# A change to a kernel

A Trainium2 kernel in raw Bass. Each change is traced through the code before it is run; then its result is given, and at the end why.

## The inputs

From the reference program:

~~~python
kernel_name = 'mk_xattn_ffn_d1_seqx_r8_f024b9'
~~~

The reference program's inputs, by name, type and shape:

~~~text
x: float32 [8, 256, 256]
ctx_512: float32 [8, 64, 64]
L0_xattn_Wq: float32 [256, 256]
L0_xattn_Wkv_expand: float32 [512, 64]
L0_xattn_Wout: float32 [256, 256]
L0_ffn_w1: float32 [1024, 256]
L0_ffn_g1: float32 [256]
L0_ffn_w2: float32 [1024, 256]
L0_ffn_g2: float32 [256]
L0_ffn_w3: float32 [256, 1024]
L0_ffn_g3: float32 [1024]
~~~

## The kernel

This version passes the check below. Parts that the changes do not touch are left out, as marked.

~~~python
import concourse.bass as bass
from concourse import mybir
from contextlib import ExitStack
fp32 = mybir.dt.float32
bf16 = mybir.dt.bfloat16
i16 = mybir.dt.int16
ALU = mybir.AluOpType
ACT = mybir.ActivationFunctionType
AX = mybir.AxisListType
P = 128
ROUND = 1.5 * 2.0 ** 23
INT_BIAS = 0x4080
MASKED = -3.0e38
CLIP = 1e-4
def need(engine, semaphore, value):
    if isinstance(value, int) and value <= 0:
        return
    engine.wait_ge(semaphore, value)
def build_program(nc, x_d, ctx_d, wq_d, wkv_d, wout_d, w1_d, g1_d, w2_d, g2_d, w3_d, g3_d, out_d):
    B, S, D = x_d.shape
    SK, L = ctx_d.shape[1:]
    H = w1_d.shape[0]
    NH = 16
    HD = D // NH
    TB = S // P
    DC = D // P
    HC = H // P
    HPC = NH // DC
    PR = HPC // 2
    BD = TB * D
    NT = B * TB
    WN = H * D // P
    BLK = WN // P
    stack = ExitStack()
    with stack:
        def sb(name, shape, dt=fp32):
            return stack.enter_context(nc.sbuf_tensor(name, shape, dt))
        def bank(name, columns=512):
            return stack.enter_context(nc.psum_tensor(name, [P, columns], fp32))
        def sem(name):
            return stack.enter_context(nc.semaphore(name))
# ... lines 42 to 46 left out
        w_in = sb("w_in", [P, 3 * WN])
# ... lines 48 to 92 left out
        wT = sb("wT", [P, 3 * WN], bf16)
        wide = bank("wide", 2048)
        bank4, bank5, bank6, bank7 = bank("bank4"), bank("bank5"), bank("bank6"), bank("bank7")
        halves = (bank6, bank7)
        down_banks, hT_banks = (bank4, bank7), (bank5, bank6)
# ... lines 98 to 118 left out
        tanh_ready, tern_ready, wT_done, wT_ready = map(sem, (
            "tanh_ready", "tern_ready", "wT_done", "wT_ready"))
        AHEAD = 6
        def from_(b, first):
            return not isinstance(b, int) or b >= first
        def late(b):
            return isinstance(b, int) and AHEAD <= b < B
        def live(b):
            return not isinstance(b, int) or b < B
# ... lines 128 to 134 left out
        eps_eps = sb("eps_eps", [P, TB])
        rms_eps = sb("rms_eps", [P, 1])
        fb_a = sb("fb_a", [P, TB])
        m_x = sb("m_x", [P, TB, 2])
        m_ahead = sb("m_ahead", [P, AHEAD * TB * 2])
        rm_x = sb("rm_x", [P, TB, 2])
        qs_x = sb("qs_x", [P, TB, 2])
        dq_x = sb("dq_x", [P, B * TB * 2])
        root_x = sb("root_x", [P, B * TB * 2])
        round_c = sb("round_c", [P, 2])
        q_x = sb("q_x", [P, TB, 2, D])
        xqT = sb("xqT", [P, B * TB, 2 * DC, P], bf16)
        gate = sb("gate", [P, 2, H])
        hh = sb("hh", [P, 2, H])
        sq_junk = sb("sq_junk", [P, 2, H], bf16)
        sum_sq = sb("sum_sq", [P, 2])
        c_h = sb("c_h", [P, 2, H])
        c_max = sb("c_max", [P, 2])
        r_h = sb("r_h", [P, 2])
        ms_h = sb("ms_h", [P, 2])
        bound_x = sb("bound_x", [P, B * TB * 2])
        bound_h = sb("bound_h", [P, 2])
        m_h = sb("m_h", [P, 2])
        rm_h = sb("rm_h", [P, 2])
        qs_h = sb("qs_h", [P, 2])
        dq_h = sb("dq_h", [P, 2])
        q_h = sb("q_h", [P, 2, H])
        hT = sb("hT", [P, 2, HC, P], bf16)
        y = sb("y", [P, 2, D])
        b_bn, b_stats, xc_ready, u_ready, b_ve, b_a, u_max_ready = map(sem, (
            "b_bn", "b_stats", "xc_ready", "u_ready", "b_ve", "b_a", "u_max_ready"))
        um_scaled, mx_ready, m_kept, rmx_ready, qsx_ready, dqx_ready, rootx_ready, boundx_ready = map(sem, (
            "um_scaled", "mx_ready", "m_kept", "rmx_ready", "qsx_ready", "dqx_ready", "rootx_ready", "boundx_ready"))
        qx_ready, xT_done, xqT_ready = map(sem, ("qx_ready", "xT_done", "xqT_ready"))
        up1_done, up2_done, gate_ready, hh_ready, sq_ready, c_ready, cm_ready = map(sem, (
            "up1_done", "up2_done", "gate_ready", "hh_ready", "sq_ready", "c_ready", "cm_ready"))
        bound_ready, w_down_ready, ms_ready, r_ready, mh_ready, rmh_ready, qsh_ready, dqh_ready = map(sem, (
            "bound_ready", "w_down_ready", "ms_ready", "r_ready", "mh_ready", "rmh_ready", "qsh_ready", "dqh_ready"))
        qh_ready, hT_done, hT_ready, down_done, y_ready = map(sem, (
            "qh_ready", "hT_done", "hT_ready", "down_done", "y_ready"))
        stored = (sem("stored_even"), sem("stored_odd"))
        last_c_ready = sem("last_c_ready")
        def low_half(ap):
            return ap.bitcast(bf16).rearrange("p (n two) -> p n two", two=2)[:, :, 0]
        def schedule(engine, slot):
            for T in range(1, 3 * TB):
                slot(T, T % TB, T // TB)
            with engine.Fori(3, B - 2) as j:
                for t in range(TB):
                    slot(TB * j + t, t, j)
            for T in range(NT - 2 * TB, NT + 3):
                slot(T, T % TB, T // TB)
        def live_tile(T):
            return not isinstance(T, int) or 0 <= T < NT
        def last_tile(T):
            return isinstance(T, int) and T == NT - 1
        def tile_cols(b, t, n=D):
            return bass.ds(b * BD + t * D, n)
        with nc.Block() as block:
            @block.sync
            def _(sp):
                def load_x(b0, n):
                    return sp.dma_start(
                        x_sb[:, b0 * BD:(b0 + n) * BD].rearrange("p (n d) -> p n d", d=D),
                        x_d[b0:b0 + n].rearrange("b (t p) d -> p (b t) d", p=P))
# ... lines 200 to 212 left out
                def store(T, t):
                    need(sp, y_ready, T + 1)
                    sp.dma_start(out_d.rearrange("b s d -> (b s) d")[bass.ds(T * P, P), :],
                                 y[:, t, :]).then_inc(stored[t], 16)
# ... lines 217 to 222 left out
            def _(pool):
# ... lines 224 to 227 left out
                g.memset(key_half[:], 1.0).then_inc(ones_set, 1)
                g.memset(neg_half[:], -0.5)
                g.memset(neg_one[:], -1.0)
                g.memset(ln_eps[:], 1e-5)
                g.memset(one_eps[:], 1.0 + 1e-8)
                g.memset(eps_eps[:], 1e-13)
                g.memset(rms_eps[:], 1e-8)
                g.memset(round_c[:, 0:1], ROUND + INT_BIAS)
                g.memset(round_c[:, 1:2], -float(INT_BIAS))
                g.memset(ones[:], 1.0).then_inc(const_set, 1)
                pool.wait_ge(ones_set, 4)
                g.affine_select(out=ident[:], in_=ident[:], compare_op=ALU.is_equal, fill=0.0, base=0,
                                pattern=[[-1, P]], channel_multiplier=1).then_inc(ident_set, 1)
                g.affine_select(out=mask_h[:], in_=mask_h[:], compare_op=ALU.is_ge, fill=MASKED, base=0,
                                pattern=[[0, HPC], [-1, SK]], channel_multiplier=1).then_inc(const_set, 1)
                g.affine_select(out=head_of[:], in_=head_of[:], compare_op=ALU.is_ge, fill=0.0, base=0,
                                pattern=[[-HD, HPC]], channel_multiplier=1).then_inc(ones_set, 1)
                g.affine_select(out=key_half[:, 0:1], in_=key_half[:, 0:1], compare_op=ALU.is_ge, fill=0.0,
                                base=SK - 1, pattern=[[0, 1]], channel_multiplier=-1)
# ... lines 247 to 251 left out
                def norm(b):
                    need(pool, stats_done, b + 1)
                    g.tensor_tensor(out=ln_ve[:], in0=ln_mv[:, :, 1], in1=ln_eps[:], op=ALU.add).then_inc(ve_done, 1)
                    need(pool, ve_done, b + 1)
                    need(pool, n_ready, b)
# ... lines 257 to 261 left out
                def keys(b):
                    need(pool, scores_done, 2 * b)
                    for c in range(1 if isinstance(b, int) and b == 0 else DC):
                        last = g.tensor_tensor(
                            out=k_diag[:, c, :, :],
                            in0=kT[:, c, bass.ds(b * SK, SK)].unsqueeze(1).to_broadcast([P, HPC, SK]),
                            in1=head_of[:].unsqueeze(2).to_broadcast([P, HPC, SK]), op=ALU.mult)
                    last.then_inc(kp_ready, 1)
                def values(b):
                    need(pool, pv_done, b)
                    v = v_all[:].rearrange("p b d -> p (b d)")[:, bass.ds(b * D, D)]
                    g.tensor_tensor(
                        out=v_pair[:], in0=v.rearrange("p (n h d) -> p n h d", h=2, d=HD),
                        in1=key_half[:].unsqueeze(1).unsqueeze(3).to_broadcast([P, 2 * PR, 2, HD]),
                        op=ALU.mult).then_inc(vp_ready, 1)
# ... lines 277 to 286 left out
                def half_sums(b):
                    need(pool, sums_ready, b)
                    for t in range(TB):
                        need(pool, probs_ready, 2 * b + t + 1)
                        e = probs[:, t, :].rearrange("p (n h k) -> p n h k", h=2, k=SK // 2)
                        last = g.tensor_tensor(out=half_sum[:, t, :, :], in0=e[:, :, 0, :], in1=e[:, :, 1, :],
                                               op=ALU.add)
                    last.then_inc(half_ready, 1)
                def factor(b):
                    need(pool, b_stats, b + 1)
                    g.tensor_tensor(out=fb_ve[:], in0=fb_mv[:, :, 1], in1=one_eps[:], op=ALU.mult).then_inc(b_ve, 1)
                    need(pool, b_ve, 2 * b + 1)
                    g.tensor_tensor(out=fb_ve[:], in0=fb_ve[:], in1=eps_eps[:], op=ALU.add).then_inc(b_ve, 1)
                    need(pool, b_ve, 2 * b + 2)
                    need(pool, qsx_ready, b)
# ... lines 302 to 310 left out
                def iteration(j):
                    if from_(j, 2):
                        factor(j - 2)
                    if live(j + 2):
                        keys(j + 2)
                    if live(j + 3):
                        norm(j + 3)
                    if from_(j, 2):
                        scaled(j - 2)
                    if live(j + 1):
                        values(j + 1)
                        half_sums(j + 1)
                def gained(T, t):
                    need(pool, hh_ready, T + 1)
                    g.tensor_tensor(out=c_h[:, t, :], in0=hh[:, t, :], in1=g3b[:], op=ALU.mult).then_inc(c_ready, 1)
                def scales(T, t, b):
                    now, before = slice(t, t + 1), slice(1 - t, 2 - t)
                    if live_tile(T - 1):
                        need(pool, cm_ready, T)
                        need(pool, bound_ready, T)
                    if live_tile(T):
                        need(pool, sq_ready, T + 1)
                        g.tensor_tensor(out=ms_h[:, now], in0=sum_sq[:, now], in1=rms_eps[:],
                                        op=ALU.add).then_inc(ms_ready, 1)
                    if live_tile(T - 1):
                        g.tensor_scalar(m_h[:, before], c_max[:, before], bound_h[:, before], 127.0, ALU.mult,
                                        ALU.max).then_inc(mh_ready, 1)
                    if live_tile(T):
                        need(pool, ms_ready, T + 1)
                        g.tensor_tensor(out=r_h[:, now], in0=ms_h[:, now], in1=neg_half[:, 0:1],
                                        op=ALU.pow).then_inc(r_ready, 1)
                    if live_tile(T - 1):
                        need(pool, mh_ready, T)
                        need(pool, y_ready, T - 2)
                        g.tensor_tensor(out=dq_h[:, before], in0=m_h[:, before], in1=w_down[:],
                                        op=ALU.mult).then_inc(dqh_ready, 1)
                    if live_tile(T):
                        need(pool, r_ready, T + 1)
                        need(pool, boundx_ready, b + 1)
                        g.tensor_tensor(out=bound_h[:, now], in0=r_h[:, now], in1=bound_x[:, bass.ds(2 * T + 1, 1)],
                                        op=ALU.mult).then_inc(bound_ready, 1)
                def slot(T, t, b):
                    if live_tile(T) and not last_tile(T):
                        gained(T, t)
                    if t == 0 and late(b + AHEAD):
                        factor(b + AHEAD)
                        scaled(b + AHEAD)
                    scales(T, t, b)
# ... lines 359 to 373 left out
            def _(pe):
                def transpose(out, in_, n=P):
                    return nc.tensor.matmul(out, in_, ident[0:n, 0:n], is_transpose=True, start=True, stop=True)
                pe.wait_ge(ident_set, 1)
                def square_T(bank_, w):
                    for kc in range(DC):
                        for oc in range(DC):
                            last = transpose(bank_[:, (kc * DC + oc) * P:(kc * DC + oc + 1) * P],
                                             w[:, oc, kc * P:(kc + 1) * P])
                    return last
                def values_of(b):
                    for n in range(2):
                        last = nc.tensor.matmul((bank4 if b % 4 == 0 else bank7)[:, n * D:(n + 1) * D], ctxT[:, b + n, :, :],
                                                wkvT[:, D:2 * D], start=True, stop=True)
                    last.then_inc(v_done, 1)
                def normT(b):
                    need(pe, n_ready, b + 1)
                    for kc in range(DC):
                        for t in range(TB):
                            last = transpose(bank6[:, kc * S + t * P:kc * S + (t + 1) * P],
                                             nrm[:, t, kc * P:(kc + 1) * P])
                    last.then_inc(nT_done, 1)
# ... lines 396 to 418 left out
                def probs_T(b, t):
# ... lines 420 to 422 left out
                    for g in range(2):
                        if t == 0 and g == 1 and isinstance(b, int) and 1 <= b <= 2:
                            pe.wait_ge(wT_ready, 2 * b)
                        if t == 1:
                            need(pe, pT_ready, 4 * b + g + 1)
# ... lines 428 to 449 left out
                def project(b):
                    need(pe, attnT_ready, b + 1)
                    for t in range(TB):
                        for c in range(DC):
                            last = nc.tensor.matmul(bank4[:, t * D:(t + 1) * D], attnT[:, c, t * P:(t + 1) * P],
                                                    woutT[:, c, :], start=(c == 0), stop=(c == DC - 1))
                    last.then_inc(wo_done, 1)
                def weights_T(i, half):
                    need(pe, tern_ready, i + 1)
                    if half == 0:
                        need(pe, pT_ready, 4 * i + 4)
                    else:
                        need(pe, wT_ready, 2 * i + 1)
                    for n in range(BLK // 2):
                        block = half * BLK // 2 + n
                        last = nc.tensor.matmul(bank7[:].bitcast(bf16)[:, n * P:(n + 1) * P],
                                                w_tern[:, block * P:(block + 1) * P], ident_h[:],
                                                is_transpose=True, start=True, stop=True)
                    last.then_inc(wT_done, 1)
                def keep_warm(n):
                    for _ in range(n):
                        nc.tensor.matmul(wide[:, 1536:1536 + P], ones[:], ones[:], start=True, stop=True)
                pe.wait_ge(const_set, 1)
                keep_warm(4)
                pe.wait_ge(wq_ld, 16)
                square_T(bank7, wq_in).then_inc(wqT_done, 1)
                keep_warm(5)
                normT(0)
                pe.wait_ge(ctx_ld, 16)
# ... lines 479 to 504 left out
                def transposed(bank_, q, n):
                    return nc.tensor.matmul(bank_[:].bitcast(bf16)[:, n * P:(n + 1) * P], low_half(q), ident_h[:],
                                            is_transpose=True, start=True, stop=True)
# ... lines 508 to 515 left out
                def iteration(j, i=None):
                    first = isinstance(j, int) and j == 0
                    if live(j + 1):
                        scores(j + 1)
                    if first:
                        pe.wait_ge(inv_ready, 1)
                        normT(2)
                        pe.wait_ge(v_set, 4)
                    probs_T(j, 0)
                    if from_(j, 3):
                        need(pe, rT_ready, j)
                        tokens_T(j - 3, bank5)
                    if first:
                        pe.wait_ge(wout_ld, 16)
                        square_T(bank5, wout_in).then_inc(woutT_done, 1)
                    else:
                        project(j - 1)
                    probs_T(j, 1)
                    if first:
                        pe.wait_ge(woutT_set, 1)
                    if from_(j, 3):
                        need(pe, xqT_ready, j - 2)
                    if live(j + 2):
                        query(j + 2)
                    if i is not None:
                        weights_T(i, 0)
                    weigh(j)
                    recip_T(j)
                    if i is not None:
                        weights_T(i, 1)
                    if live(j + 3):
                        normT(j + 3)
                pe.wait_ge(abs_done, 3)
                nc.tensor.matmul(bank6[:, 0:3], ones[:], abs_sum[:], start=True, stop=True).then_inc(wsum_done, 1)
                for j in range(3):
                    iteration(j, j)
                pe.wait_ge(wT_ready, 6)
                with pe.Fori(3, 5) as j:
                    iteration(j)
                iteration(5)
                iteration(6)
                def xqT_cols(T, n):
                    return xqT[:].rearrange("p t n k -> p (t n k)")[:, bass.ds((T * 2 * DC + n) * P, P)]
                def up(T, t, b, w):
                    if w == 0:
                        need(pe, xqT_ready, b + 1)
                        need(pe, gate_ready, T)
                    else:
                        need(pe, hh_ready, T)
                    w_cols = wT[:, w * WN:(w + 1) * WN].rearrange("p (n c k) -> p n c k", c=DC, k=P)
                    for n in range(H // 512):
                        for c in range(DC):
                            last = nc.tensor.matmul(wide[:, (w * 2 + n) * 512:(w * 2 + n + 1) * 512],
                                                    xqT_cols(T, w * DC + c), w_cols[:, 4 * n:4 * n + 4, c, :],
                                                    start=(c == 0), stop=(c == DC - 1))
                    last.then_inc((up1_done, up2_done)[w], 1)
                def hidden_T(T, t):
                    need(pe, qh_ready, T + 1)
                    need(pe, hT_ready, T - 1)
                    for n in range(HC):
                        last = transposed(hT_banks[t], q_h[:, t, n * P:(n + 1) * P], n)
                    last.then_inc(hT_done, 1)
                def down(T, t):
                    need(pe, hT_ready, T + 1)
                    if isinstance(T, int) and T in (1, 3):
                        pe.wait_ge(xqT_ready, AHEAD + 1 + T // 2)
                    need(pe, y_ready, T - 1)
                    w_cols = wT[:, 2 * WN:3 * WN].rearrange("p (o n k) -> p n o k", o=DC, k=P)
                    for n in range(HC):
                        last = nc.tensor.matmul(down_banks[t][:, 0:D], hT[:, t, n, :], w_cols[:, n, :, :],
                                                start=(n == 0), stop=(n == HC - 1))
                    last.then_inc(down_done, 1)
                def slot(T, t, b):
                    if live_tile(T + 1):
                        up(T + 1, 1 - t, b + t, 1)
                    if live_tile(T + 2):
                        up(T + 2, t, b + 1, 0)
                    if live_tile(T - 2):
                        down(T - 2, t)
                    if live_tile(T - 1):
                        hidden_T(T - 1, 1 - t)
                    if t == 0 and late(b + AHEAD - 1) and b > 0:
                        need(pe, y_ready, 2 * (b - 1))
                        tokens_T(b + AHEAD - 1, bank7)
                need(pe, shifted, 2 * B)
                up(0, 0, 0, 0)
# ... lines 602 to 615 left out
            def _(act):
                a = nc.scalar
                def normalise(b):
                    need(act, nb_done, 2 * b + 2)
                    need(act, nT_done, b)
                    for t in range(TB):
                        last = a.activation(nrm[:, t, :], x_sb[:, tile_cols(b, t)], ACT.Identity,
                                            scale=ln_rstd[:, t:t + 1], bias=ln_nb[:, t:t + 1])
                    last.then_inc(n_ready, 1)
                def norm_T_copy(b):
                    need(act, nT_done, b + 1)
                    a.copy(nT[:].rearrange("p c s -> p (c s)"), bank6[:]).then_inc(nT_ready, 1)
                def query_copy(b):
                    need(act, q_done, b + 1)
                    need(act, scores_done, 2 * b)
                    a.copy(qT[:].rearrange("p c s -> p (c s)"), bank5[:]).then_inc(qT_ready, 1)
                def probs_T_copy(b, t):
                    for g in range(2):
                        need(act, pT_done, 4 * b + 2 * t + g + 1)
                        a.copy(probsT[:, g * PR:(g + 1) * PR, t * P:(t + 1) * P],
                               halves[g][:].rearrange("p (n s) -> p n s", s=P)).then_inc(pT_ready, 1)
                def recip_widen(b):
                    need(act, recip_ready, b + 1)
                    a.copy(recip_w[:].rearrange("p t (n d) -> p (t n) d", d=HD),
                           recip[:].rearrange("p t n -> p (t n)").unsqueeze(2).to_broadcast(
                               [P, TB * NH, HD])).then_inc(recip_wide, 1)
                def recip_T_copy(b):
                    need(act, rT_done, b + 1)
                    a.copy(recipT[:].rearrange("p c s -> p (c s)"), bank5[:]).then_inc(rT_ready, 1)
                def exponentials(b, t):
                    need(act, shifted, 2 * b + t + 1)
                    a.activation(probs[:, t, :], probs[:, t, :], ACT.Exp).then_inc(probs_ready, 1)
                def abs_sums(i):
                    a.activation(wT[:, bass.ds(i * WN, WN)], w_in[:, bass.ds(i * WN, WN)], ACT.Abs,
                                 accum_out=abs_sum[:, bass.ds(i, 1)]).then_inc(abs_done, 1)
                def weight_tanh(i):
                    a.activation(w_tanh[:], w_in[:, bass.ds(i * WN, WN)], ACT.Tanh,
                                 scale=w_inv[:, bass.ds(i, 1)]).then_inc(tanh_ready, 1)
                act.dma_start(wq_in[:], wq_d.rearrange("(n p) l -> p n l", p=P)).then_inc(wq_ld, 16)
                normalise(0)
                norm_T_copy(0)
                query_copy(0)
                act.wait_ge(kT_done, 1)
                a.copy(kT[:, 1, :], wide[:, 1536:2048]).then_inc(kT_set, 1)
                for i in range(3):
                    if i == 2:
                        normalise(1)
                        norm_T_copy(1)
                    act.wait_ge(w_ld[i], 16)
                    abs_sums(i)
                query_copy(1)
                for n, bank_ in ((4, bank4), (6, bank7)):
                    act.wait_ge(v_done, n // 2 + 1)
                    a.copy(v_all[:, n:n + 2, :].rearrange("p b d -> p (b d)"), bank_[:]).then_inc(v_set, 1)
                exponentials(0, 0)
                exponentials(0, 1)
                normalise(2)
                def quantise(b):
                    need(act, u_ready, b + 1)
                    need(act, qsx_ready, b + 1)
                    need(act, xT_done, b)
                    for t in range(TB):
                        for w in range(2):
                            last = a.activation(q_x[:, t, w, :], u[:, t, w, :], ACT.Identity,
                                                scale=qs_x[:, t, w:w + 1], bias=round_c[:, 0:1])
                        last.then_inc(qx_ready, 1)
                def tokens_T_copy(b, bank_):
                    need(act, xT_done, b + 1)
                    n = TB * 2 * DC * P
                    a.activation(xqT[:].rearrange("p t n k -> p (t n k)")[:, bass.ds(b * n, n)], bank_[:].bitcast(i16),
                                 ACT.Identity, bias=round_c[:, 1:2]).then_inc(xqT_ready, 1)
                def iteration(j, meanwhile=None):
                    if from_(j, 1):
                        recip_T_copy(j - 1)
                    if live(j + 2):
                        norm_T_copy(j + 2)
                    if from_(j, 3):
                        quantise(j - 3)
                    if meanwhile is not None:
                        meanwhile()
                    recip_widen(j)
                    probs_T_copy(j, 0)
                    if isinstance(j, int) and j == 0:
                        act.wait_ge(woutT_done, 1)
                        a.copy(woutT[:].rearrange("p c s -> p (c s)"), bank5[:]).then_inc(woutT_set, 1)
                    if from_(j, 3):
                        tokens_T_copy(j - 3, bank5)
                    probs_T_copy(j, 1)
                    if live(j + 3):
                        normalise(j + 3)
                    if isinstance(j, int) and j == B - 3:
                        act.wait_ge(ln_in, 1)
                        a.activation(w_ln[:], w_ln[:], ACT.Ln).then_inc(ln_out, 1)
                    if live(j + 2):
                        query_copy(j + 2)
                    if live(j + 1):
                        exponentials(j + 1, 0)
                        exponentials(j + 1, 1)
                act.wait_ge(const_set, 3)
                act.wait_ge(inv_ready, 1)
                for j in range(3):
                    iteration(j, lambda: weight_tanh(j))
# ... lines 718 to 720 left out
                def silu(T, t, b):
                    need(act, up1_done, T + 1)
                    need(act, dqx_ready, b + 1)
                    a.activation(gate[:, t, :], wide[:, 0:H], ACT.Silu,
                                 scale=dq_x[:, bass.ds(2 * T, 1)]).then_inc(gate_ready, 1)
                def square(T, t, b):
                    need(act, hh_ready, T + 1)
                    need(act, rootx_ready, b + 1)
                    a.activation(sq_junk[:, t, :], hh[:, t, :], ACT.Square, scale=root_x[:, bass.ds(2 * T + 1, 1)],
                                 accum_out=sum_sq[:, t:t + 1]).then_inc(sq_ready, 1)
                def hidden_T_copy(T, t):
                    need(act, hT_done, T + 1)
                    a.activation(hT[:, t, :, :].rearrange("p n k -> p (n k)"), hT_banks[t][:].bitcast(i16), ACT.Identity,
                                 bias=round_c[:, 1:2]).then_inc(hT_ready, 1)
                def slot(T, t, b):
                    if live_tile(T + 1):
                        silu(T + 1, 1 - t, b + t)
                    if live_tile(T):
                        square(T, t, b)
                    if t == 0 and late(b + AHEAD - 1) and b > 0:
                        quantise(b + AHEAD - 1)
                    if t == 1 and late(b + AHEAD - 1) and b > 0:
                        tokens_T_copy(b + AHEAD - 1, bank7)
                    if live_tile(T - 2):
                        hidden_T_copy(T - 2, t)
                recip_T_copy(5)
                quantise(3)
                recip_widen(6)
                probs_T_copy(6, 0)
                tokens_T_copy(3, bank5)
                probs_T_copy(6, 1)
                exponentials(7, 0)
                recip_T_copy(6)
                exponentials(7, 1)
# ... lines 755 to 767 left out
            def _(dve):
                v = nc.vector
                def measure(b):
                    need(dve, stats_done, b)
                    need(dve, nb_done, 2 * b)
                    for t in range(TB):
                        v.bn_stats(ln_bn[:, t, :], x_sb[:, tile_cols(b, t)]).then_inc(bn_done, 1)
                    need(dve, bn_done, 2 * b + 2)
                def aggregate(b):
                    for t in range(TB):
                        last = v.bn_aggr(ln_mv[:, t, :], ln_bn[:, t, :])
                    last.then_inc(stats_done, 1)
                def by_head(ap, t):
                    return ap[:].rearrange("p (t n k) -> p t n k", t=TB, k=SK)[:, t, :, :]
                def maximum(b, t):
                    need(dve, scores_done, 2 * b + t + 1)
                    v.tensor_reduce(out=row_max[:, t, :], in_=by_head(wide, t), op=ALU.max,
                                    axis=AX.X).then_inc(max_ready, 1)
                def shift(b, t):
                    need(dve, max_ready, 2 * b + t + 1)
                    need(dve, pT_done, 4 * b - 2 + 2 * t if not isinstance(b, int) or b else 0)
                    v.tensor_tensor(probs[:, t, :].rearrange("p (n k) -> p n k", k=SK), by_head(wide, t),
                                    row_max[:, t, :].unsqueeze(2).to_broadcast([P, NH, SK]),
                                    ALU.subtract).then_inc(shifted, 1)
                def sums(b):
                    need(dve, half_ready, b + 1)
                    v.tensor_reduce(out=row_sum[:], in_=half_sum[:], op=ALU.add, axis=AX.X).then_inc(sums_ready, 1)
                    need(dve, sums_ready, b + 1)
                    need(dve, recip_wide, b)
                    v.reciprocal(recip[:], row_sum[:]).then_inc(recip_ready, 1)
                def divide(b):
                    need(dve, pv_done, b + 1)
                    need(dve, rT_ready, b + 1)
                    v.tensor_tensor(attnT[:].rearrange("p c s -> p (c s)"), bank4[:],
                                    recipT[:].rearrange("p c s -> p (c s)"), ALU.mult).then_inc(attnT_ready, 1)
                def residual(b):
                    need(dve, wo_done, b + 1)
                    cols = bass.ds(b * BD, BD)
                    v.tensor_tensor(x_sb[:, cols], bank4[:], x_sb[:, cols], ALU.add).then_inc(bank4_free, 1)
                def ternary(i):
                    need(dve, tanh_ready, i + 1)
                    v.tensor_scalar(w_tern[:], w_tanh[:], ROUND, ROUND, ALU.add, ALU.subtract).then_inc(tern_ready, 1)
                def weights_T_copy(i, half):
                    need(dve, wT_done, 2 * i + half + 1)
                    v.tensor_copy(wT[:, (2 * i + half) * (WN // 2):(2 * i + half + 1) * (WN // 2)],
                                  bank7[:].bitcast(bf16)).then_inc(wT_ready, 1)
                dve.wait_ge(ident_set, 1)
                v.tensor_copy(ident_h[:], ident[:]).then_inc(cast_set, 1)
# ... lines 816 to 832 left out
                def values_copy(b, n):
                    dve.wait_ge(v_done, n)
                    v.tensor_copy(v_all[:, b:b + 2, :].rearrange("p b d -> p (b d)"),
                                  (bank4 if b % 4 == 0 else bank7)[:]).then_inc(v_set, 1)
                values_copy(0, 1)
                values_copy(2, 2)
# ... lines 839 to 849 left out
                def step(instruction):
                    steps[0] += 1
                    instruction.then_inc(ws_step, 1)
                    dve.wait_ge(ws_step, steps[0])
# ... lines 854 to 859 left out
                def measure_sum(b):
                    for t in range(TB):
                        v.bn_stats(fb_bn[:, t, :], x_sb[:, tile_cols(b, t)]).then_inc(b_bn, 1)
                    need(dve, b_bn, 2 * b + 2)
                def aggregate_sum(b):
                    for t in range(TB):
                        last = v.bn_aggr(fb_mv[:, t, :], fb_bn[:, t, :])
                    last.then_inc(b_stats, 1)
                def centre(b):
                    need(dve, b_stats, b + 1)
                    for t in range(TB):
                        last = v.tensor_scalar(xc[:, t, :], x_sb[:, tile_cols(b, t)], fb_mv[:, t, 0:1], None,
                                               ALU.subtract)
                    last.then_inc(xc_ready, 1)
                def token_max(b):
                    need(dve, u_ready, b + 1)
                    v.tensor_reduce(out=u_max[:], in_=u[:], op=ALU.max, axis=AX.X,
                                    apply_absolute_value=True).then_inc(u_max_ready, 1)
                def scales_1(b):
                    need(dve, b_a, b + 1)
                    need(dve, u_max_ready, b + 1)
                    v.tensor_tensor(m_x[:], u_max[:], fb_a[:].unsqueeze(2).to_broadcast([P, TB, 2]),
                                    ALU.mult).then_inc(um_scaled, 1)
                def scales_2(b):
                    need(dve, um_scaled, b + 1)
                    v.tensor_scalar(m_x[:], m_x[:], CLIP, None, ALU.max).then_inc(mx_ready, 1)
                def scales_3(b):
                    need(dve, mx_ready, b + 1)
                    v.reciprocal(rm_x[:], m_x[:]).then_inc(rmx_ready, 1)
                    if late(b):
                        product_scales(b, 1, m_x[:])
                    else:
                        v.tensor_copy(m_ahead[:, bass.ds(b * 2 * TB, 2 * TB)],
                                      m_x[:].rearrange("p t w -> p (t w)")).then_inc(m_kept, 1)
                def scales_4(b):
                    need(dve, rmx_ready, b + 1)
                    need(dve, qx_ready, 2 * b)
                    v.scalar_tensor_tensor(out=qs_x[:], in0=rm_x[:], scalar=127.0,
                                           in1=fb_a[:].unsqueeze(2).to_broadcast([P, TB, 2]), op0=ALU.mult,
                                           op1=ALU.mult).then_inc(qsx_ready, 1)
                    if late(b):
                        root_scales(b, 1)
                def product_scales(b, n, m):
                    v.tensor_tensor(dq_x[:, b * 2 * TB:(b + n) * 2 * TB].rearrange("p (t w) -> p t w", w=2), m,
                                    w_ath[:, 0:2].unsqueeze(1).to_broadcast([P, n * TB, 2]),
                                    ALU.mult).then_inc(dqx_ready, n)
                def kept_product_scales(b, n):
                    dve.wait_ge(m_kept, b + n)
                    product_scales(b, n, m_ahead[:, b * 2 * TB:(b + n) * 2 * TB].rearrange("p (t w) -> p t w", w=2))
                def root_scales(b, n):
                    cols = slice(b * 2 * TB, (b + n) * 2 * TB)
                    need(dve, dqx_ready, b + n)
                    v.tensor_scalar(root_x[:, cols], dq_x[:, cols], float(H) ** -0.5, None,
                                    ALU.mult).then_inc(rootx_ready, n)
                    v.tensor_scalar(bound_x[:, cols], dq_x[:, cols], 127 / CLIP, None,
                                    ALU.mult).then_inc(boundx_ready, n)
                def iteration(j, i=None):
                    front = from_(j, 2)
                    sums(j)
                    if from_(j, 1):
                        divide(j - 1)
                    if live(j + 3):
                        measure(j + 3)
                    maximum(j + 1, 0)
                    if i is not None:
                        ternary(i)
                    if live(j + 3):
                        aggregate(j + 3)
                    if from_(j, 1):
                        residual(j - 1)
                    maximum(j + 1, 1)
                    if from_(j, 1):
                        need(dve, bank4_free, j + 1)
                    shift(j + 1, 0)
                    shift(j + 1, 1)
                    if i is not None:
                        weights_T_copy(i, 0)
                    if isinstance(j, int) and j == B - 2:
                        divide(j)
                    if from_(j, 1):
                        measure_sum(j - 1)
                    if i == 2:
                        weights_T_copy(i, 1)
                    if front:
                        token_max(j - 2)
                        scales_1(j - 2)
                    if from_(j, 1) and not front and i is None:
                        need(dve, b_bn, 2)
                    if from_(j, 1):
                        aggregate_sum(j - 1)
                    if front:
                        scales_2(j - 2)
                    if from_(j, 1):
                        centre(j - 1)
                    if front:
                        scales_3(j - 2)
                    if i is not None and i < 2:
                        weights_T_copy(i, 1)
                    if front:
                        scales_4(j - 2)
                def log_branch():
                    dve.wait_ge(ln_out, 1)
                    step(v.tensor_scalar(log, w_ln[:], 0.5, None, ALU.mult))
                    step(v.tensor_tensor(diff, poly, log, ALU.subtract))
                    step(v.tensor_tensor(diff, diff, small, ALU.mult))
                    step(v.tensor_tensor(w_ath[:], log, diff, ALU.add))
                    v.tensor_scalar(w_ath[:], w_ath[:], 1.0 / 127, None, ALU.mult).then_inc(ath_ready, 1)
                    dve.wait_ge(ath_ready, 1)
                    v.tensor_scalar(w_down[:], w_ath[:, 2:3], CLIP / 127, None, ALU.mult).then_inc(w_down_ready, 1)
                step(v.tensor_tensor(sq, w_s[:], w_s[:], ALU.mult))
                step(v.tensor_scalar(poly, sq, 1.0 / 13, None, ALU.mult))
                for n in (11, 9, 7, 5, 3):
                    step(v.scalar_tensor_tensor(out=poly, in0=poly, scalar=1.0 / n, in1=sq, op0=ALU.add, op1=ALU.mult))
                step(v.scalar_tensor_tensor(out=poly, in0=poly, scalar=1.0, in1=w_s[:], op0=ALU.add, op1=ALU.mult))
                step(v.tensor_scalar(one_minus, w_s[:], -1.0, 1.0, ALU.mult, ALU.add))
                step(v.reciprocal(one_minus, one_minus))
                step(v.tensor_scalar(small, w_s[:], 0.25, None, ALU.is_lt))
                v.scalar_tensor_tensor(out=w_ln[:], in0=w_s[:], scalar=1.0, in1=one_minus, op0=ALU.add,
                                       op1=ALU.mult).then_inc(ln_in, 1)
                iteration(0, 0)
                iteration(1, 1)
                iteration(2, 2)
                with dve.Fori(3, 5) as j:
                    iteration(j)
                iteration(5)
                log_branch()
                kept_product_scales(0, 4)
                iteration(6)
                def gated(T, t):
                    need(dve, gate_ready, T + 1)
                    need(dve, up2_done, T + 1)
                    v.tensor_tensor(hh[:, t, :], gate[:, t, :], wide[:, H:2 * H], ALU.mult).then_inc(hh_ready, 1)
                def gained(T, t):
                    need(dve, hh_ready, T + 1)
                    v.tensor_tensor(c_h[:, t, :], hh[:, t, :], g3b[:], ALU.mult).then_inc(last_c_ready, 1)
                def quantise_hidden(T, t):
                    need(dve, qsh_ready, T + 1)
                    need(dve, hT_done, T - 1)
                    v.tensor_scalar(q_h[:, t, :], c_h[:, t, :], qs_h[:, t:t + 1], ROUND + INT_BIAS, ALU.mult,
                                    ALU.add).then_inc(qh_ready, 1)
                def hidden_max(T, t):
                    if last_tile(T):
                        dve.wait_ge(last_c_ready, 1)
                    else:
                        need(dve, c_ready, T + 1)
                    v.tensor_reduce(out=c_max[:, t:t + 1], in_=c_h[:, t, :], op=ALU.max, axis=AX.X,
                                    apply_absolute_value=True).then_inc(cm_ready, 1)
                def hidden_recip(T, t):
                    need(dve, cm_ready, T + 1)
                    v.reciprocal(rm_h[:, t:t + 1], c_max[:, t:t + 1]).then_inc(rmh_ready, 1)
                def hidden_scale(T, t):
                    one = slice(t, t + 1)
                    need(dve, rmh_ready, T + 1)
                    need(dve, bound_ready, T + 1)
                    v.tensor_scalar(qs_h[:, one], rm_h[:, one], 127.0, bound_h[:, one], ALU.mult, ALU.min).then_inc(qsh_ready, 1)
                def finish(T, t, b):
                    need(dve, down_done, T + 1)
                    need(dve, dqh_ready, T + 1)
                    need(dve, stored[t], 16 * b)
                    v.scalar_tensor_tensor(out=y[:, t, :], in0=down_banks[t][:, 0:D], scalar=dq_h[:, t:t + 1],
                                           in1=x_sb[:, bass.ds(T * D, D)], op0=ALU.mult,
                                           op1=ALU.add).then_inc(y_ready, 1)
                def slot(T, t, b):
                    front, measured = t == 1 and late(b + AHEAD), t == 0 and late(b + AHEAD) and T > 0
                    a = b + AHEAD
                    if live_tile(T) and not (isinstance(T, int) and T == 0):
                        gated(T, t)
                    if last_tile(T):
                        gained(T, t)
                    if live_tile(T - 1):
                        hidden_max(T - 1, 1 - t)
                    if front:
                        token_max(a)
                    if measured:
                        measure_sum(a)
                    if live_tile(T - 3):
                        finish(T - 3, 1 - t, b - 2 + t)
                    if front:
                        scales_1(a)
                    if measured:
                        aggregate_sum(a)
                    if front:
                        scales_2(a)
                    if measured:
                        centre(a)
                    if live_tile(T - 1):
                        hidden_recip(T - 1, 1 - t)
                    if front:
                        scales_3(a)
                    if live_tile(T - 1):
                        hidden_scale(T - 1, 1 - t)
                        quantise_hidden(T - 1, 1 - t)
                    if front:
                        scales_4(a)
                sums(7)
                residual(6)
                root_scales(0, 4)
                gated(0, 0)
                need(dve, bank4_free, 8)
                measure_sum(6)
                token_max(5)
                divide(7)
# ... lines 1062 to 1073 left out
_INS = ["x", "ctx_512", "L0_xattn_Wq", "L0_xattn_Wkv_expand", "L0_xattn_Wout", "L0_ffn_w1", "L0_ffn_g1",
        "L0_ffn_w2", "L0_ffn_g2", "L0_ffn_w3", "L0_ffn_g3"]
def kernel(**inputs):
# ... lines 1077 to 1081 left out
    for name in _INS:
        a = np.ascontiguousarray(inputs[name])
        arrays[f"in_{name}"] = a
        args.append(nc.dram_tensor(f"in_{name}", a.shape, mybir.dt.from_np(a.dtype), kind="ExternalInput").ap())
    out = nc.dram_tensor("out", inputs["x"].shape, fp32, kind="ExternalOutput").ap()
# ... lines 1087 to 1090 left out
~~~

## The check

Each version is built for the chip and then run in the instruction-level simulator with its race detector on. The run must end, and the outputs must be finite and agree with the reference within bounds. A version can fail by a data race, a semaphore race, a deadlock, NaN or inf, wrong values, a read of memory that it has not written, or a refusal by the build. The simulator fills memory that was never written with NaN and refuses most reads of bytes that still belong to an earlier tile.

## Change 1, to the kernel above

~~~diff
--- before.py
+++ after.py
@@ -4,6 +4,7 @@
 fp32 = mybir.dt.float32
 bf16 = mybir.dt.bfloat16
 i16 = mybir.dt.int16
+fp16 = mybir.dt.float16
 ALU = mybir.AluOpType
 ACT = mybir.ActivationFunctionType
 AX = mybir.AxisListType
@@ -11,6 +12,8 @@
 ROUND = 1.5 * 2.0 ** 23
 INT_BIAS = 0x4080
 MASKED = -3.0e38
+HALF_BIAS = 0x6480
+HALF_ZERO = 1152.0
 CLIP = 1e-4
 def need(engine, semaphore, value):
     if isinstance(value, int) and value <= 0:
@@ -141,10 +144,10 @@
         qs_x = sb("qs_x", [P, TB, 2])
         dq_x = sb("dq_x", [P, B * TB * 2])
         root_x = sb("root_x", [P, B * TB * 2])
-        round_c = sb("round_c", [P, 2])
+        round_c = sb("round_c", [P, 3])
         q_x = sb("q_x", [P, TB, 2, D])
         xqT = sb("xqT", [P, B * TB, 2 * DC, P], bf16)
-        gate = sb("gate", [P, 2, H])
+        gate = w_in[:, 0:2 * H].rearrange("p (t h) -> p t h", t=2)
         hh = sb("hh", [P, 2, H])
         sq_junk = sb("sq_junk", [P, 2, H], bf16)
         sum_sq = sb("sum_sq", [P, 2])
@@ -159,7 +162,10 @@
         qs_h = sb("qs_h", [P, 2])
         dq_h = sb("dq_h", [P, 2])
         q_h = sb("q_h", [P, 2, H])
-        hT = sb("hT", [P, 2, HC, P], bf16)
+        hT = sb("hT", [P, 2, HC, P], fp16)
+        ones_h = sb("ones_h", [P, P], fp16)
+        offset_h = sb("offset_h", [P, P], fp16)
+        w_col = sb("w_col", [P, D], fp16)
         y = sb("y", [P, 2, D])
         b_bn, b_stats, xc_ready, u_ready, b_ve, b_a, u_max_ready = map(sem, (
             "b_bn", "b_stats", "xc_ready", "u_ready", "b_ve", "b_a", "u_max_ready"))
@@ -174,6 +180,7 @@
             "qh_ready", "hT_done", "hT_ready", "down_done", "y_ready"))
         stored = (sem("stored_even"), sem("stored_odd"))
         last_c_ready = sem("last_c_ready")
+        half_set, col_done, col_ready = map(sem, ("half_set", "col_done", "col_ready"))
         def low_half(ap):
             return ap.bitcast(bf16).rearrange("p (n two) -> p n two", two=2)[:, :, 0]
         def schedule(engine, slot):
@@ -234,6 +241,9 @@
                 g.memset(rms_eps[:], 1e-8)
                 g.memset(round_c[:, 0:1], ROUND + INT_BIAS)
                 g.memset(round_c[:, 1:2], -float(INT_BIAS))
+                g.memset(round_c[:, 2:3], ROUND + HALF_BIAS)
+                g.memset(ones_h[:], 1.0)
+                g.memset(offset_h[:], -HALF_ZERO / P).then_inc(half_set, 1)
                 g.memset(ones[:], 1.0).then_inc(const_set, 1)
                 pool.wait_ge(ones_set, 4)
                 g.affine_select(out=ident[:], in_=ident[:], compare_op=ALU.is_equal, fill=0.0, base=0,
@@ -322,6 +332,7 @@
                         half_sums(j + 1)
                 def gained(T, t):
                     need(pool, hh_ready, T + 1)
+                    need(pool, qh_ready, T - 1)
                     g.tensor_tensor(out=c_h[:, t, :], in0=hh[:, t, :], in1=g3b[:], op=ALU.mult).then_inc(c_ready, 1)
                 def scales(T, t, b):
                     now, before = slice(t, t + 1), slice(1 - t, 2 - t)
@@ -466,6 +477,14 @@
                                                 w_tern[:, block * P:(block + 1) * P], ident_h[:],
                                                 is_transpose=True, start=True, stop=True)
                     last.then_inc(wT_done, 1)
+                def column_sums():
+                    pe.wait_ge(wT_ready, 6)
+                    pe.wait_ge(half_set, 1)
+                    w_cols = wT[:, 2 * WN:3 * WN].rearrange("p (o n k) -> p n o k", o=DC, k=P)
+                    for n in range(HC):
+                        last = nc.tensor.matmul(bank7[:, 0:D], ones_h[:], w_cols[:, n, :, :],
+                                                start=(n == 0), stop=(n == HC - 1))
+                    last.then_inc(col_done, 1)
                 def keep_warm(n):
                     for _ in range(n):
                         nc.tensor.matmul(wide[:, 1536:1536 + P], ones[:], ones[:], start=True, stop=True)
@@ -549,7 +568,8 @@
                 nc.tensor.matmul(bank6[:, 0:3], ones[:], abs_sum[:], start=True, stop=True).then_inc(wsum_done, 1)
                 for j in range(3):
                     iteration(j, j)
-                pe.wait_ge(wT_ready, 6)
+                column_sums()
+                pe.wait_ge(col_ready, 1)
                 with pe.Fori(3, 5) as j:
                     iteration(j)
                 iteration(5)
@@ -582,9 +602,10 @@
                     need(pe, y_ready, T - 1)
                     w_cols = wT[:, 2 * WN:3 * WN].rearrange("p (o n k) -> p n o k", o=DC, k=P)
                     for n in range(HC):
-                        last = nc.tensor.matmul(down_banks[t][:, 0:D], hT[:, t, n, :], w_cols[:, n, :, :],
-                                                start=(n == 0), stop=(n == HC - 1))
-                    last.then_inc(down_done, 1)
+                        nc.tensor.matmul(down_banks[t][:, 0:D], hT[:, t, n, :], w_cols[:, n, :, :],
+                                         start=(n == 0), stop=False)
+                    nc.tensor.matmul(down_banks[t][:, 0:D], offset_h[:], w_col[:],
+                                     start=False, stop=True).then_inc(down_done, 1)
                 def slot(T, t, b):
                     if live_tile(T + 1):
                         up(T + 1, 1 - t, b + t, 1)
@@ -728,10 +749,11 @@
                     need(act, rootx_ready, b + 1)
                     a.activation(sq_junk[:, t, :], hh[:, t, :], ACT.Square, scale=root_x[:, bass.ds(2 * T + 1, 1)],
                                  accum_out=sum_sq[:, t:t + 1]).then_inc(sq_ready, 1)
-                def hidden_T_copy(T, t):
-                    need(act, hT_done, T + 1)
-                    a.activation(hT[:, t, :, :].rearrange("p n k -> p (n k)"), hT_banks[t][:].bitcast(i16), ACT.Identity,
-                                 bias=round_c[:, 1:2]).then_inc(hT_ready, 1)
+                def quantise_hidden(T, t):
+                    need(act, qsh_ready, T + 1)
+                    need(act, hT_done, T - 1)
+                    a.activation(q_h[:, t, :], c_h[:, t, :], ACT.Identity, scale=qs_h[:, t:t + 1],
+                                 bias=round_c[:, 2:3]).then_inc(qh_ready, 1)
                 def slot(T, t, b):
                     if live_tile(T + 1):
                         silu(T + 1, 1 - t, b + t)
@@ -741,8 +763,8 @@
                         quantise(b + AHEAD - 1)
                     if t == 1 and late(b + AHEAD - 1) and b > 0:
                         tokens_T_copy(b + AHEAD - 1, bank7)
-                    if live_tile(T - 2):
-                        hidden_T_copy(T - 2, t)
+                    if live_tile(T - 1):
+                        quantise_hidden(T - 1, 1 - t)
                 recip_T_copy(5)
                 quantise(3)
                 recip_widen(6)
@@ -957,6 +979,9 @@
                         weights_T_copy(i, 1)
                     if front:
                         scales_4(j - 2)
+                def column_sums_copy():
+                    dve.wait_ge(col_done, 1)
+                    v.tensor_copy(w_col[:], bank7[:, 0:D]).then_inc(col_ready, 1)
                 def log_branch():
                     dve.wait_ge(ln_out, 1)
                     step(v.tensor_scalar(log, w_ln[:], 0.5, None, ALU.mult))
@@ -979,6 +1004,7 @@
                 iteration(0, 0)
                 iteration(1, 1)
                 iteration(2, 2)
+                column_sums_copy()
                 with dve.Fori(3, 5) as j:
                     iteration(j)
                 iteration(5)
@@ -991,12 +1017,13 @@
                     v.tensor_tensor(hh[:, t, :], gate[:, t, :], wide[:, H:2 * H], ALU.mult).then_inc(hh_ready, 1)
                 def gained(T, t):
                     need(dve, hh_ready, T + 1)
+                    need(dve, qh_ready, T - 1)
                     v.tensor_tensor(c_h[:, t, :], hh[:, t, :], g3b[:], ALU.mult).then_inc(last_c_ready, 1)
-                def quantise_hidden(T, t):
-                    need(dve, qsh_ready, T + 1)
-                    need(dve, hT_done, T - 1)
-                    v.tensor_scalar(q_h[:, t, :], c_h[:, t, :], qs_h[:, t:t + 1], ROUND + INT_BIAS, ALU.mult,
-                                    ALU.add).then_inc(qh_ready, 1)
+                def hidden_T_copy(T, t):
+                    need(dve, hT_done, T + 1)
+                    need(dve, down_done, T - 1)
+                    v.tensor_copy(hT[:, t, :, :].rearrange("p n k -> p (n k)").bitcast(fp32),
+                                  hT_banks[t][:]).then_inc(hT_ready, 1)
                 def hidden_max(T, t):
                     if last_tile(T):
                         dve.wait_ge(last_c_ready, 1)
@@ -1032,8 +1059,11 @@
                         token_max(a)
                     if measured:
                         measure_sum(a)
-                    if live_tile(T - 3):
-                        finish(T - 3, 1 - t, b - 2 + t)
+                    if live_tile(T - 1):
+                        hidden_recip(T - 1, 1 - t)
+                        hidden_scale(T - 1, 1 - t)
+                    if live_tile(T - 2):
+                        hidden_T_copy(T - 2, t)
                     if front:
                         scales_1(a)
                     if measured:
@@ -1042,14 +1072,10 @@
                         scales_2(a)
                     if measured:
                         centre(a)
-                    if live_tile(T - 1):
-                        hidden_recip(T - 1, 1 - t)
+                    if live_tile(T - 3):
+                        finish(T - 3, 1 - t, b - 2 + t)
                     if front:
                         scales_3(a)
-                    if live_tile(T - 1):
-                        hidden_scale(T - 1, 1 - t)
-                        quantise_hidden(T - 1, 1 - t)
-                    if front:
                         scales_4(a)
                 sums(7)
                 residual(6)
~~~

### Trace

1. The diff, in order.
 - `fp16`, `HALF_BIAS = 0x6480` and `HALF_ZERO = 1152.0` are added.
 - `round_c` grows to 3 columns. `gate` becomes a view of `w_in[:, 0:2 * H]`.
 - `hT` becomes fp16. New buffers are `ones_h`, `offset_h` and `w_col`; new semaphores are `half_set`, `col_done` and `col_ready`.
 - Pool: three memsets; `gained` also waits `qh_ready` T-1.
 - PE: `column_sums` into bank7 after iteration 2; a ninth matmul ends `down`.
 - ACT: `hidden_T_copy` goes out, `quantise_hidden` comes in.
 - DVE: the reverse swap; `column_sums_copy` after iteration 2; DVE `gained` waits `qh_ready`; the slot is reordered.

2. Sizes. A bank holds 512 fp32. `weights_T_copy` moves WN/2 bf16 elements from one whole bank, so WN = 2048. The two `t*D` pieces of bank4 give D = 256, hence H = 1024, HC = 8, TB = 2. B = 8 and NT = 16. `w_in` has 6144 fp32 columns and `gate` takes 2048 of them. SBUF use falls by 8 KiB and grows by about 1 KiB, so space closes.

3. Does the number trick hold? ROUND has bits 0x4B400000 and spacing 1, so ROUND + 0x6480 + q carries 0x6480 + q in its low half. In fp16, 0x6480 is 1024 + 128 = 1152 with spacing 1 up to 2048. With |q| ≤ 127 the values run from 1025 to 1279, all exact. ACT adds with an fp32 affine and one rounding, as the Trainium skill's ScalarE page states, so rounding to an integer holds.

4. The transpose moves 16-bit patterns with `ident_h`, at unit step and in even count. The new copy reads `hT_banks[t][:]` as 512 fp32 and writes `hT[:, t]` bitcast to fp32, 1024 fp16 = 512 words. Words like 0x64806480 are finite normal fp32, so an fp32 to fp32 copy preserves them.

5. Correction term. `ones_h` against `w_cols` over 8 blocks puts each column's sum on all 128 partitions. The weights are ternary, so |sum| ≤ 1024, exact in fp16. `offset_h` is -1152/128 = -9; 128 partitions times -9 times the sum gives -1152 times the sum. Partial sums stay below 1279·1024, about 1.3 million, exact in fp32. The group has `start` on n == 0 only and `stop` on the ninth matmul, and bank4 or bank7 holds one group at a time. An fp16 stationary with a bf16 moving operand is a new mix; both are 2-byte and the Trainium skill does not say they must match. This remains a small build risk.

6. Who writes the new bytes before reading? `round_c[:, 2:3]` is set before the `const_set` memset, and ACT runs `act.wait_ge(const_set, 3)`. `ones_h` and `offset_h` precede `half_set`, which PE awaits; Pool memsets have the same partition ownership per core. `w_col` is covered by `pe.wait_ge(col_ready, 1)`.

7. Is `gate` over `w_in` a race? Printed readers of `w_in` are `abs_sums` and `weight_tanh`, on ACT. `weight_tanh(2)` increments `tanh_ready`, then DVE `ternary`, PE `weights_T`, `wT_ready` 6, then `up`, then `up1_done`, which `silu` awaits. The chain is ordered. Lines 48 to 92, which could hold another view of `w_in`, are left out.

8. Bank7 for `column_sums`. `wT_ready` 6 means `weights_T_copy(2, 1)` has read bank7; `weights_T(2, 0)` awaited `pT_ready` 12, so the probability copies of iteration 2 are done. The next writer, `probs_T(3, 0)`, follows the `col_ready` wait. Could that wait deadlock? DVE reaches the copy after iteration 2, which needs `scores(3)`, `project(1)`, `probs_T(2, 1)`, all from PE iteration 2, and Pool's `scaled(0)`. Pool before that needs `scores_done` 8 in `keys(4)`, met by `scores(3)`, and `stats_done` 6 from DVE `aggregate(5)`. No printed wait reaches PE iteration 3; `scaled` and `factor` are partly left out.

9. `c_h` now has its last reader on ACT. `gained(T)` waits `qh_ready` T-1, so quantising of T-2 is complete. For T = 2 that is 1; for T = 7, 6. DVE `gained(15)` waits 14, covering tile 13. `qs_h[t]` is overwritten in `hidden_scale(T)`, which follows `hidden_max(T)`, which waits `c_ready` T+1; that passed through the same `qh_ready` T-1. Closed.

10. `q_h` writes wait `hT_done` T-1, so `hidden_T(T-2)` has read the slot. `hT` writes wait `down_done` T-1, so `down(T-2)` has finished. `hidden_T(T)` waits `hT_ready` T-1 before rewriting bank5 or bank6.

11. The old `hT_ready` came from ACT, whose order also covered `tokens_T_copy(…, bank7)`. Is that lost for `down` in bank7? `down(1)` has `xqT_ready` 7 and `down(3)` has 8, which are the tokens copies of b = 6 and 7. `tokens_T(7)` waits `y_ready` 2, so `finish(1)` has read bank7. Explicit waits carry it.

12. Other orders from the removed DVE quantise: `hh[t]` is rewritten by `gated(T)`; slot T-1 held `hidden_max(T-2)` (`c_ready`) and `hidden_scale(T-2)` (`bound_ready`, after `sq_ready`), so both readers are done. `bound_h` is rewritten after `hh_ready` or `sq_ready` of T+2, after DVE `hidden_scale(T)` in slot T+1.

13. Deadlock by slot. In slot T, DVE scales T-1 (needs Pool slot T-1), then ACT quantises T-1, then PE `hidden_T(T-1)`. DVE `hidden_T_copy(T-2)` needs PE slot T-1 and `down(T-4)`; PE `down(T-2)` in slot T needs that copy. `finish(T-3)` needs `down(T-3)` of PE slot T-1. Pool `gained(T)` needs ACT slot T-1.
 - Slot 1: hidden_scale(0), quantise tile 0, `hidden_T(0)`.
 - Slot 2: the copy of tile 0 precedes `aggregate_sum(7)`, which feeds Pool's `factor(7)`; neither the copy nor `hidden_scale(1)` needs Pool past slot 1.
 - Slot 4: `tokens_T(7)` needs `finish(1)`, fed by `down(1)` of slot 3, which needs ACT slot 3's tokens copy, placed before its quantise.
 - Slots 16 to 18: quantise 15, copy and down 15, finish 15. No cycle.

14. `scales_3` and `scales_4` now stand together; `scales_4` still waits `rmx_ready`. `hidden_recip` and `hidden_scale` keep `cm_ready` and `rmh_ready`. Each new semaphore has one producer, and the moved `qh_ready` and `hT_ready` each keep one producing engine.

15. Weighing: no failure was found. The riskiest new access is the rewrite of `c_h` under ACT's read, closed by `need(pool, qh_ready, T - 1)`. Residual risks are the mixed fp16/bf16 operands and unseen views of `w_in`. The forecast is a pass.

Verdict before the run: it passes the check (chance of passing: 83 in 100).

### Result

The version passed the check. It also gave the right result on a Trainium2 chip.

## Why change 1 passed

A near version was refused by the build:

~~~text
AssertionError: ran out of SBUF while allocating tensor y (dt.float32[128, 2, 256]); need 2048B, have 1472B (base=227872, top=229344)
  line 1113, in kernel: build_program(nc, *args, out)
  line 169, in build_program: y = sb("y", [P, 2, D])
  line 40, in sb: return stack.enter_context(nc.sbuf_tensor(name, shape, dt))
~~~

From that version to this one:

~~~diff
--- before.py
+++ after.py
@@ -148,5 +148,5 @@
         q_x = sb("q_x", [P, TB, 2, D])
         xqT = sb("xqT", [P, B * TB, 2 * DC, P], bf16)
-        gate = sb("gate", [P, 2, H])
+        gate = w_in[:, 0:2 * H].rearrange("p (t h) -> p t h", t=2)
         hh = sb("hh", [P, 2, H])
         sq_junk = sb("sq_junk", [P, 2, H], bf16)
~~~

The place where this change could most easily break is SBUF space. It adds `ones_h` (256 bytes per partition), `offset_h` (256) and `w_col` (512), and one 4-byte column of `round_c`: 1028 bytes before any padding.

The near version keeps `gate = sb("gate", [P, 2, H])`, which is 2·1024·4 = 8192 bytes. Its build stops at `y = sb("y", [P, 2, D])`: `y` needs 2048 bytes and 1472 are left (229344 - 227872), so 576 are missing. Without the 1028 added bytes `y` would have fitted, which agrees with the starting kernel building.

The line that keeps it right is `gate = w_in[:, 0:2 * H].rearrange("p (t h) -> p t h", t=2)`. It allocates nothing and so returns 8192 bytes, far more than the shortfall. The rule, that the allocations must end by the top address, comes from the message.

The view is safe in the printed code. Columns 0 to 2047 are weight 0, last read in print by `weight_tanh(0)` on ACT. `silu` writes `gate` after `up1_done`. That follows PE's wait for `wT_ready` 6, and hence `ternary` and all three `tanh_ready` increments. The passing run agrees.

The trace in hindsight. The forecast was right. Step 2 decided it: 8 KiB out, about 1 KiB in; step 7 showed that the freed columns are dead before `silu` writes them. No step's conclusion is false. Step 9's statement that `hidden_max(T)` waits `c_ready` T+1 does not hold for tile 15: there it waits `last_c_ready`, which DVE's `gained` raises after its own `qh_ready` wait.

Step 2 compared growth only and formed no total; the near version's message now supplies one. In step 12 the `bound_h` order rests on DVE issue order; the stronger closing is `need(pool, qh_ready, T - 1)`, since that count implies `qsh_ready`. Pool's `gained` skips tile 15; there ACT's `square(15)`, whose `sq_ready` Pool awaits, follows `quantise_hidden(13)`, which waits `qsh_ready` 14.

The pass settles two doubts: the fp16 stationary with a bf16 moving operand builds, and no unseen view of `w_in` harmed the run. Steps 7 and 8 leaned on left-out lines (views of `w_in`; `factor` and `scaled`).

To carry over. When a change adds small buffers to a nearly full SBUF, add up the bytes against the space left. Where a large buffer becomes a view of an older one, check that the older buffer's last reader is ordered before the view's first write.
